# A change to a kernel

A Trainium2 kernel in raw Bass for eight cores. Each change is traced through the code before it is run; then its result is given, and at the end why.

## The inputs

From the reference program:

~~~python
kernel_name = 'mk_prb_d1_jaxref_2048_974eb0'
def setup_inputs(seed: int = 0):
    np.random.seed(seed)
    _w = jnp.asarray
    def _L0_attn_setup():
        import jax, jax.numpy as jnp
        import numpy as np
        NUM_HEADS = 16
        WINDOW = 128
        PERSIST = 16
        key = jax.random.key(seed)
        ks = jax.random.split(key, 6)
        B, S, D, L = (2, 2048, 2048, 512)
        sd = 1.0 / np.sqrt(D)
        sl = 1.0 / np.sqrt(L)
        return {'x': jax.random.normal(ks[0], (B, S, D), dtype=jnp.float32), 'Wq': jax.random.normal(ks[1], (D, D), dtype=jnp.float32) * sd, 'Wkv': jax.random.normal(ks[2], (D, L), dtype=jnp.float32) * sd, 'Wk': jax.random.normal(ks[3], (L, D), dtype=jnp.float32) * sl, 'Wv': jax.random.normal(ks[4], (L, D), dtype=jnp.float32) * sl, 'Wo': jax.random.normal(ks[5], (D, D), dtype=jnp.float32) * sd}
    _L0_attn_in = _L0_attn_setup()
    def _L0_ffn_setup():
        import jax, jax.numpy as jnp
        import numpy as np
        B, S, D, DFF = (4, 4096, 2048, 8192)
        CAPACITY_FACTOR = 0.5
        K = int(CAPACITY_FACTOR * S)
        key = jax.random.key(seed)
        ks = jax.random.split(key, 5)
        hidden_states = jax.random.normal(ks[0], (B, S, D), dtype=jnp.float32)
        router_weight = jax.random.normal(ks[1], (D,), dtype=jnp.float32) * 0.02
        router_bias = jnp.zeros((1,), dtype=jnp.float32)
        w1 = jax.random.normal(ks[2], (D, DFF), dtype=jnp.float32) * (1.0 / np.sqrt(D))
        b1 = jnp.zeros((DFF,), dtype=jnp.float32)
        w2 = jax.random.normal(ks[3], (DFF, D), dtype=jnp.float32) * (1.0 / np.sqrt(DFF))
        b2 = jnp.zeros((D,), dtype=jnp.float32)
        return {'hidden_states': hidden_states, 'router_weight': router_weight, 'router_bias': router_bias, 'w1': w1, 'b1': b1, 'w2': w2, 'b2': b2}
    _L0_ffn_in = _L0_ffn_setup()
    _d = {
        "L0_attn_x": _L0_attn_in["x"],
        "L0_attn_Wq": _L0_attn_in["Wq"],
        "L0_attn_Wkv": _L0_attn_in["Wkv"],
        "L0_attn_Wk": _L0_attn_in["Wk"],
        "L0_attn_Wv": _L0_attn_in["Wv"],
        "L0_attn_Wo": _L0_attn_in["Wo"],
        "L0_ffn_router_weight": _L0_ffn_in["router_weight"],
        "L0_ffn_router_bias": _L0_ffn_in["router_bias"],
        "L0_ffn_w1": _L0_ffn_in["w1"],
        "L0_ffn_b1": _L0_ffn_in["b1"],
        "L0_ffn_w2": _L0_ffn_in["w2"],
        "L0_ffn_b2": _L0_ffn_in["b2"],
    }
    _x0 = _d["L0_attn_x"]
    _d["L0_attn_x"] = jax.random.normal(jax.random.fold_in(jax.random.key(seed), 1), (16, 2048, 2048), dtype=_x0.dtype)
    del _x0
    return _d
~~~

## The kernel

This version passes the check below. Parts that the changes do not touch are left out, as marked.

~~~python
import numpy as np
import ml_dtypes
import concourse.bass as bass
import concourse.mybir as mybir
from concourse.bass_utils import run_bass_kernel_spmd
F32 = mybir.dt.float32
BF16 = mybir.dt.bfloat16
F16 = mybir.dt.float16
AF = mybir.ActivationFunctionType
ALU = mybir.AluOpType
AX = mybir.AxisListType
BF = ml_dtypes.bfloat16
NCORES = 8
BPC = 2
S = 2048
Dm = 2048
DFF = 8192
L = 512
H = 16
HD = 128
PER = 16
BLK = 512
NB = BPC * S // BLK
BPB = S // BLK
NS = BLK // 128
NIT = NS * H
N_IT = NB * NIT
FB = 1024
NFB = BPC * S // FB
FS = FB // 128
NT = BPC * S // 128
SCALE = float(1.0 / np.sqrt(HD))
BIG = 1.0e30
EPS = 1e-5
RT = 8
RS = 12
KS = 6
RB = 6
G_Q, G_KV, G_H = 0, 8, 10
N_GRP = 42
# ... lines 41 to 43 left out
WS_ID = {5: 0, 2: 1, 6: 2, 7: 3, 1: 4}
# ... lines 45 to 47 left out
NG = 4 * NFB
T_WK, T_WV, T_WO = 0, 4, 8
N_TILES = 24
def _build_masks():
    m = np.full((3, 128, 272), BIG, dtype=np.float32)
    r = np.arange(128)[:, None]
    j = np.arange(256)[None, :]
    m[0, :, :256][(j >= 128) & (j <= 128 + r)] = 0.0
    m[1, :, :256][(j <= 15) | ((j >= r + 1) & (j <= r + 128))] = 0.0
    m[2, :, :256][(j >= r + 1) & (j <= r + 128)] = 0.0
    m[2, :, 256:] = 0.0
    return m.astype(BF)
# ... lines 60 to 71 left out
        self.begin, self.end = [], []
# ... lines 73 to 100 left out
    def x_buffer(self, t):
        if t < FS:
            return t
        return (8, 9, 7, 4, 5, 6, 8, 9)[t - FS] if t < 2 * FS else 7
    def x_uses(self, t):
        return [i for i in range(t + 1) if self.x_buffer(i) == self.x_buffer(t)]
    def stored(self, v):
        return sum(self.casts[i] for i in range(v % 2, v + 1, 2))
    def q_stored(self, m):
        return max(p for p, (v, n, tb) in enumerate(self.pos) if tb == m // 2 and n < G_H)
class Second:
    def __init__(self):
        self.units = []
        self.index = {}
        self.ring = []
        self.ring_end = []
        self.ring_period = []
        self.first_tile = {}
        self.parts = {}
# ... lines 120 to 126 left out
        self.base += [(NB - 1, sl, pr) for pr in range(2) for sl in range(4)]
    def tiles(self, p, ids):
        n = len(self.ring)
        self.ring += ids
        self.ring_end += [None] * len(ids)
        self.ring_period += [p] * len(ids)
        return n
    def unit(self, key, engine, n):
        g = len(self.units)
        self.units.append(key)
        self.index[key] = g
        self.first_tile[g] = n
        self.n_evac[engine] += 1
        self.evac.append((engine, self.n_evac[engine]))
        return g
    def period(self, p):
        todo = []
        def out(m, subs):
            for sl in range(4):
                n = self.tiles(p, [T_WO + sl * 4 + r for r in range(4)])
                for s in subs:
                    g = self.unit(("wo", m, sl, s), "V", n)
                    todo.append((g, 0, 2))
                    todo.append((g, 1, 2))
                self.ring_end[n:n + 4] = [len(self.units)] * 4
        if 1 <= p < NB:
            out(p - 1, range(NS))
        if p + 1 < NB:
            for t in range(4):
                n = self.tiles(p, [T_WK + t])
                for j in range(4):
                    todo.append((self.unit(("k", p + 1, t * 4 + j), "A", n), 0, 1))
                self.ring_end[n] = len(self.units)
            for t in range(4):
                n = self.tiles(p, [T_WV + t])
                for s in range(NS):
                    todo.append((self.unit(("v", p + 1, t, s), "V", n), 0, 1))
                self.ring_end[n] = len(self.units)
        if p == NB - 1:
            out(p, (0, 1))
        if p == NB:
            out(p - 1, (2, 3))
        cost = {"wo": 8, "k": 4, "v": 4}
        if 0 <= p < NB:
            total = sum(cost[self.units[g][0]] for g, _, _ in todo)
            self.nslots[p] = NIT
            done = 0
            for part in todo:
                key = self.units[part[0]]
                c = cost[key[0]]
                first = 2 * H + 5 if key[:2] == ("wo", p) else 0
                begin = 2 * H if p == 0 else 0
                l = begin + int((done + c / 2) * (NIT - begin) / total)
                l = max(first, min(NIT - 1, l))
                self.parts.setdefault((p, l), []).append(part)
                done += c
        else:
            first = 0 if p < 0 else 4
            l = first - 1
            for part in todo:
                if part[1] == 0:
                    l += 1
                self.parts.setdefault((p, l), []).append(part)
            self.nslots[p] = l + 2
    def finished(self, slot):
        return [g for g, part, of in self.parts.get(slot, []) if part == of - 1]
def build():
    nc = bass.Bass("TRN2", target_bir_lowering=False)
    F = First()
    P = Second()
    U = P.index
    x_d = nc.dram_tensor("x", [BPC, S, Dm], F32, kind="ExternalInput").ap()
    wq_d = nc.dram_tensor("wq", [Dm, Dm], F32, kind="ExternalInput").ap()
    wkv_d = nc.dram_tensor("wkv", [Dm, L], F32, kind="ExternalInput").ap()
    wk_d = nc.dram_tensor("wk", [L, Dm], F32, kind="ExternalInput").ap()
    wv_d = nc.dram_tensor("wv", [L, Dm], F32, kind="ExternalInput").ap()
    wo_d = nc.dram_tensor("wo", [Dm, Dm], F32, kind="ExternalInput").ap()
    rw_d = nc.dram_tensor("rw", [Dm], F32, kind="ExternalInput").ap()
    rb_d = nc.dram_tensor("rb", [1], F32, kind="ExternalInput").ap()
    w1_d = nc.dram_tensor("w1", [Dm, DFF], F32, kind="ExternalInput").ap()
    b1_d = nc.dram_tensor("b1", [DFF], F32, kind="ExternalInput").ap()
    w2_d = nc.dram_tensor("w2", [DFF, Dm], F32, kind="ExternalInput").ap()
    b2_d = nc.dram_tensor("b2", [Dm], F32, kind="ExternalInput").ap()
    y_d = nc.dram_tensor("y", [BPC, S, Dm], F32, kind="ExternalOutput").ap()
    wt_d = nc.dram_tensor("wt", [N_TILES, 128, 4, 512], BF16).ap()
    w2s_d = nc.dram_tensor("w2s", [4, 7, 2, 2, 128, 4, 512], BF16).ap()
    xnT_d = nc.dram_tensor("xnT_d", [4, 128, 2, 4, 8, 128], F16).ap()
    h_d = nc.dram_tensor("h_d", [NFB, 32, 128, 2048], BF16).ap()
    q_d = nc.dram_tensor("q_d", [NFB, 128, H, 2, BLK], BF16).ap()
    kvl_d = nc.dram_tensor("kvl_d", [NFB, 128, 4, 2, BLK], BF16).ap()
    wr_d = nc.dram_tensor("wr_d", [N_GRP, 128, 2, 8, 256], BF16).ap()
    part_d = nc.dram_tensor("part_d", [NFB, 4, 128, FS, 512], F32).ap()
# ... lines 219 to 222 left out
    def att_source(t):
        if t < T_WV:
            w, r, c = wk_d, 0, t - T_WK
        elif t < T_WO:
            w, r, c = wv_d, 0, t - T_WV
        else:
            w, r, c = wo_d, (t - T_WO) % 4, (t - T_WO) // 4
        return w[r * 512:(r + 1) * 512,
                 c * 512:(c + 1) * 512].rearrange("(c p) n -> p c n", p=128)
    def group_source(n, half):
        if n < G_KV:
            w, c = wq_d, n
        elif n < G_H:
            w, c = wkv_d, n - G_KV
        else:
            w, c = w1_d, n - G_H
        return w[half * 1024:(half + 1) * 1024,
                 c * 256:(c + 1) * 256].rearrange("(c p) n -> p c n", p=128)
    _BASE = 16512
    def A(name, shape, dtype, offset):
        return nc.alloc_sbuf_tensor_at(name, shape, dtype, offset=_BASE + offset)
# ... lines 244 to 298 left out
    p_sb = [A("p_sb%d" % j, [128, 384], BF16, o_s + 768 * j) for j in range(4)]
    pT_sb = [A("pT_sb%d" % j, [128, 384], BF16, o_s + 3072 + 768 * j) for j in range(2)]
    kper = [A("kper%d" % j, [128, H, PER], BF16, o_s + 4608 + 512 * j) for j in range(2)]
    negmax = [A("negmax%d" % j, [128, 1], F32, o_s + 5632 + 32 * j) for j in range(4)]
    rsum = [A("rsum%d" % j, [128, 1], F32, o_s + 5760 + 32 * j) for j in range(4)]
    rinv = [A("rinv%d" % j, [128, 1], F32, o_s + 5888 + 32 * j) for j in range(4)]
    acc = A("acc", [128, 4, FS, 512], F32, o_z)
    hS = [A("hS%d" % j, [128, 8, 512], BF16, o_z + 65536 + 8192 * j) for j in range(2)]
    ring2 = [A("ring2_%d" % j, [128, 4, 512], BF16, o_z + 81920 + 4096 * j) for j in range(RS)]
    hT = [A("hT0", [128, 8, 2, 2, 512], BF16, o_z + 169984),
          A("hT1", [128, 8, 2, 2, 512], BF16, o_z + 131072)]
    base2 = [A("base2_%d" % j, [128, 2, 256], F32, o_s + 2048 * j) for j in range(3)]
    ps_f = [nc.alloc_psum_tensor("ps%d" % j, [128, 512], F32) for j in range(8)]
    ps_d, ps_s, ps_p, ps_o = ps_f[0:4], ps_f[4:6], ps_f[6], ps_f[7]
    def as_bf(ps):
        return ps[:].bitcast(BF16)
    def as_h(ps):
        return ps[:].bitcast(F16)
    def sem(name):
        return nc.alloc_semaphore(name)
    d_id, d_b1, d_mask, d_small = sem("d_id"), sem("d_b1"), sem("d_mask"), sem("d_small")
    v_set, g_zero, t_set, a_set = sem("v_set"), sem("g_zero"), sem("t_set"), sem("a_set")
    l_x = [sem("l_x%d" % j) for j in range(10)]
# ... lines 322 to 335 left out
    l_kvl = [sem("l_kvl%d" % j) for j in range(2)]
# ... lines 337 to 341 left out
    t_pT, a_pT, t_av, a_av = sem("t_pT"), sem("a_pT"), sem("t_av"), sem("a_av")
# ... lines 343 to 348 left out
    def x_rows(t):
        return x_d[t * 128 // S, t * 128 % S:t * 128 % S + 128, :]
    NPOS = len(F.pos)
    NV = len(F.visits)
    def f1_done(p, m):
        return 7 * p + F1_AT[m]
    A5, A2, A12, A21, A22, A11 = range(1, 7)
    V12, VY, V21, VU, V22, V11 = range(1, 7)
    def f1_event(p, i):
        return 6 * p + i
    def f1_bank(p, m):
        return ps_f[(F.slot[p] + F1_BANK[m]) % 8]
    def tr_bank(t, hf):
        return ps_f[(F.tr_slot[t] + hf) % 8]
# ... lines 363 to 376 left out
    def wait_bank_left(e, b):
        n = len(F.owner)
        wait_slot_free(e, max(i for i in range(n - 8, n) if i % 8 == b))
    def wait_results_stored(e, p):
        for j in range(2):
            e.wait_ge(st_h[j], 16 * len(range(j, p + 1, 2)))
    def wait_rows_loaded(e, t):
        e.wait_ge(l_x[F.x_buffer(t)], 16 * len(F.x_uses(t)))
    def wait_all_base_stored(e):
        for j in range(RB):
            e.wait_ge(st_part[j], 16 * len(range(j, len(P.base), RB)))
    evac_sem = {"V": v_d, "A": a_d}
    def wait_unit_evicted(e, g):
        engine, n = P.evac[g]
        e.wait_ge(evac_sem[engine], n)
    def wait_evicted(e, key):
        wait_unit_evicted(e, U[key])
    def wait_tile(e, n):
        e.wait_ge(l_ring[n % RT], 16 * (n // RT + 1))
    def f2_done(G, st, k):
        return 56 * G + 8 * st + k + 1
    def f2_added(G, st, k):
        uses = [F2_USES[m] for m in F2_ORDER]
        return 80 * G + 8 * sum(uses[:st]) + uses[st] * (k + 1)
    def f2_tile(G, st, D, ch):
        return 28 * G + 4 * st + 2 * D + ch
    S_AT = {7: 1, 1: 2, 6: 3, 2: 4, 5: 5}
    S_BUF = {7: 0, 1: 1, 6: 0, 2: 1, 5: 0}
    T_AT = {6: 1, 3: 2, 1: 3, 4: 4, 7: 5}
    WS_AT = {5: 1, 2: 1, 1: 2, 6: 3, 7: 3}
    B_ADD = [((1, 0), (1, 4), (1, 2)), ((0, 1), (1, 3), (1, 5)),
             ((0, 0), (2, 1), (2, 5)), ((1, 1), (2, 2), (3, 3))]
    def base_n(m, sl, s):
        return P.base.index((m, sl, s // 2))
    def slot_k(n):
        return n % KS
    def window(it):
        t = it // NIT % BPB * NS + it % NIT // H
        return t >= 1, t >= 2
    def columns(it):
        back, first = window(it)
        return slice(0 if back else 128, 272 if first else 256)
    def tensor_program(e):
        def setup():
            e.wait_ge(d_id, 48)
            e.wait_ge(d_small, 48)
            e.wait_ge(v_set, 1)
            e.transpose(as_bf(ps_f[0])[:, 0:16], stg_bf[:], id_bf[0:16, 0:16]).then_inc(t_set, 1)
            e.wait_ge(d_b1, 16)
            e.transpose(ps_f[1][:, 0:64], stg_f32[:], id_f32[0:64, 0:64]).then_inc(t_set, 1)
            e.matmul(ps_f[2][:, 0:1], ones_row[:], rb_sb[:], start=True,
                     stop=True).then_inc(t_set, 1)
        def transposes(t):
            e.wait_ge(a_xn, t + 1)
            src = xn0[t % 3] if t < FS else xn
            for hf in range(2):
                a = F.tr_slot[t] + hf
                if a >= 8:
                    wait_slot_free(e, a - 8)
                for c in range(8):
                    i = e.transpose(as_h(tr_bank(t, hf))[:, c * 128:(c + 1) * 128],
                                    src[:, 8 * hf + c, :], id_h[:])
                i.then_inc(t_tr, 1)
        def gate(t):
            e.wait_ge(v_tr, t + 1)
            e.wait_ge(a_tr, t + 1)
            if t == 0:
                e.wait_ge(a_set, 1)
            for c in range(16):
                src = (xr[t // FS][:, t % FS // 4, c // 8, t % 4, c % 8, :] if t < 2 * FS
                       else xnt[:, c // 8, c % 8, :])
                i = e.matmul(tr_bank(t, 0)[:, 0:1], src, rwT[:, c:c + 1],
                             start=(c == 0), stop=(c == 15))
            i.then_inc(t_gate, 1)
# ... lines 451 to 491 left out
        def ffn2(G, st):
# ... lines 493 to 496 left out
            for k in range(8):
                D, s = k // 4, k % 4
                if st > 0:
                    e.wait_ge(v_f2, f2_added(G, st - 1, k))
                elif G > 0:
                    e.wait_ge(v_f2, f2_added(G - 1, 6, k))
                elif k < 4:
                    wait_unit_evicted(e, len(P.units) - 4 + (k - len(P.units)) % 4)
                elif k < 6:
                    e.wait_ge(a_exp, N_IT)
                elif k == 6:
                    e.wait_ge(a_pT, N_IT)
                else:
                    e.wait_ge(a_av, N_IT)
                if k == 0 and st == 0:
                    e.wait_ge(l_hT[G % 2], 16 * (G // 2 + 1))
                if k == 0 and m in S_AT:
                    e.wait_ge(v_S, 5 * G + S_AT[m])
                out = ps_f[k][:].rearrange("p (h n) -> p h n", h=2)
                bias = G % 4 == 0 and m in (4, 3)
                if bias:
# ... lines 518 to 520 left out
                for c in range(8):
                    tile = f2_tile(G, st, D, c // 4)
                    if s == 0 and c % 4 == 0:
                        e.wait_ge(l_ring2[tile % RS], 16 * (tile // RS + 1))
                    i = e.matmul(ps_f[k][:], a[:, c, s * 128:(s + 1) * 128],
                                 ring2[tile % RS][:, c % 4, :],
                                 start=(c == 0 and m not in (6, 7) and not bias), stop=(c == 7),
                                 skip_group_check=m in (6, 7))
                i.then_inc(t_f2, 1)
        def dense(g, part, parts):
            key = P.units[g]
            kind, m = key[0], key[1]
            ps, n = ps_d[g % 4], P.first_tile[g]
            if part == 0:
                if g >= 4:
                    wait_unit_evicted(e, g - 4)
                else:
                    wait_bank_left(e, g)
            if kind == "k":
                j = key[2] % 4
                if j == 0:
                    wait_tile(e, n)
                if key[2] == 0:
                    e.wait_ge(l_kvl[m % 2], 16 * (m // 2 + 1))
                for c in range(4):
                    i = e.matmul(ps[:], ring[n % RT][:, c, j * 128:(j + 1) * 128],
                                 kvlatT[m % 2][:, c, :], start=(c == 0), stop=(c == 3))
            elif kind == "v":
                s = key[3]
                if s == 0:
                    wait_tile(e, n)
                for c in range(4):
                    i = e.matmul(ps[:], kvlatT[m % 2][:, c, s * 128:(s + 1) * 128],
                                 ring[n % RT][:, c, :], start=(c == 0), stop=(c == 3))
            else:
                sl, s = key[2], key[3]
                if sl == 0 and part == 0:
                    e.wait_ge(a_av, m * NIT + (s + 1) * H)
                for c in range(part * 8, part * 8 + 8):
                    if s % 2 == 0 and c % 4 == 0:
                        wait_tile(e, n + c // 4)
                    i = e.matmul(ps[:], qT[m % 2][:, c, s * 128:(s + 1) * 128],
                                 ring[(n + c // 4) % RT][:, c % 4, :],
                                 start=(c == 0), stop=(c == 15))
            if part == parts - 1:
                i.then_inc(t_d, 1)
        def scores(it):
            m, s, h = it // NIT, it % NIT // H, it % H
            b2 = it % 2
            if it % NIT == 0:
                e.wait_ge(l_q[m % 2], 16 * (m // 2 + 1))
                wait_evicted(e, ("k", m, 15))
            if it % (NIT * BPB) == 0:
                e.wait_ge(v_per, 2 * (m // BPB) + 1)
            if it >= 2:
                e.wait_ge(a_exp, it - 1)
            else:
                wait_bank_left(e, 4 + b2)
            back, first = window(it)
            q = qT[m % 2][:, h, s * 128:(s + 1) * 128]
            a, b = slot_k(m * NS + s + KS - 1), slot_k(m * NS + s)
            ps = ps_s[b2]
            if back and a < b:
                i = e.matmul(ps[:, 0:256].rearrange("p (s n) -> p s n", n=128), q,
                             kbuf[:, a:b + 1, h, :], start=True, stop=True)
            else:
                if back:
                    e.matmul(ps[:, 0:128], q, kbuf[:, a, h, :], start=True, stop=True)
                i = e.matmul(ps[:, 128:256], q, kbuf[:, b, h, :], start=True, stop=True)
            if first:
                i = e.matmul(ps[:, 256:272], q, kper[m // BPB][:, h, :],
                             start=True, stop=True)
            i.then_inc(t_sc, 1)
        def transpose_p(it):
            b4 = it % 4
            e.wait_ge(v_p, it + 1)
            if it >= 1:
                e.wait_ge(a_pT, it)
            else:
                wait_bank_left(e, 6)
            back, first = window(it)
            pT = as_bf(ps_p)
            for c in [0] * back + [1] + [2] * first:
                i = e.transpose(pT[:, c * 128:(c + 1) * 128],
                                p_sb[b4][:, c * 128:(c + 1) * 128], id_bf[:])
            i.then_inc(t_pT, 1)
        def attend(it):
            m, s, h = it // NIT, it % NIT // H, it % H
            if it % NIT == 0:
                wait_evicted(e, ("v", m, 3, NS - 1))
            if it % (NIT * BPB) == 0:
                e.wait_ge(v_per, 2 * (m // BPB) + 2)
            e.wait_ge(a_pT, it + 1)
            if it >= 1:
                e.wait_ge(a_av, it)
            else:
                wait_bank_left(e, 7)
            back, first = window(it)
            p = pT_sb[it % 2]
            hs = slice(h * 128, (h + 1) * 128)
            keys = [vbuf[:, slot_k(m * NS + s + KS - 1), hs], vbuf[:, slot_k(m * NS + s), hs],
                    vper[m // BPB][:, hs]]
            seen = [0] * back + [1] + [2] * first
            for c in seen:
                i = e.matmul(ps_o[:, 0:128], keys[c], p[:, c * 128:(c + 1) * 128],
                             start=(c == seen[0]), stop=(c == seen[-1]))
            i.then_inc(t_av, 1)
        setup()
        for t in range(FS):
            transposes(t)
            if t >= 1:
                gate(t - 1)
        gate(FS - 1)
        for p in range(NPOS):
            ffn1(p)
        for p, l in P.slots:
            it = p * NIT + l
            if 0 <= it < N_IT and p >= 0:
                scores(it)
            for g, part, parts in P.parts.get((p, l), []):
                dense(g, part, parts)
            if 0 <= it - 2 < N_IT and p >= 0:
                transpose_p(it - 2)
            if 0 <= it - 3 < N_IT and p >= 0:
                attend(it - 3)
        for G in range(NG):
            for st in range(7):
                ffn2(G, st)
    def vector_program(e):
# ... lines 650 to 652 left out
        def norm_stats(t):
            wait_rows_loaded(e, t)
            src = xs[F.x_buffer(t)]
            for k in range(4):
                e.bn_stats(bnst[t % 2][:, k * 6:(k + 1) * 6],
                           src[:, k * 512:(k + 1) * 512]).then_inc(v_bn, 1)
            e.wait_ge(v_bn, 4 * (t + 1))
            e.bn_aggr(mvar[t % 2][:], bnst[t % 2][:]).then_inc(v_mv, 1)
            e.wait_ge(v_mv, t + 1)
            e.tensor_scalar(vareps[:, t:t + 1], mvar[t % 2][:, 1:2], EPS, None,
                            ALU.add).then_inc(v_var, 1)
        def norm_coef(t):
            e.wait_ge(g_rstd, t + 1)
            e.scalar_tensor_tensor(s1c[:, t:t + 1], mvar[t % 2][:, 0:1], -1.0,
                                   rstd[:, t:t + 1], ALU.mult, ALU.mult).then_inc(v_s, 1)
            e.tensor_scalar(s0c[:, t:t + 1], rstd[:, t:t + 1], 1.0, None,
                            ALU.add).then_inc(v_s, 1)
        def evict_tr(t):
            if t < 2 * FS:
                e.wait_ge(t_tr, 2 * t + 1)
                dst = xr[t // FS][:, t % FS // 4, 0, t % 4, :, :]
            else:
                e.wait_ge(t_tr, 2 * t + 2)
                dst = xnt[:, 0, :, :]
            e.tensor_copy(dst, as_h(tr_bank(t, 0)).rearrange("p (c n) -> p c n", n=128)
                          ).then_inc(v_tr, 1)
        def weight_sum(v, i):
            x, out = wraw[v % 2], wsum[v % 2]
            if i == 0:
                e.wait_ge(l_w[v % 2], 32 * (v // 2 + 1))
                if v >= 2:
                    e.wait_ge(t_f1, f1_done(F.end[v - 2], 7))
                e.tensor_tensor(out[:, 0:2].rearrange("q i c n -> q c i n"),
                                x[:, 0].rearrange("q c (i n) -> q c i n", i=2),
# ... lines 687 to 798 left out
        e.tensor_scalar(gcol[:], tgate[:], 0.5, 0.5, ALU.mult, ALU.add).then_inc(v_gate, 1)
        e.tensor_scalar(ngcol[:], tgate[:], -0.5, -0.5, ALU.mult, ALU.add).then_inc(v_gate, 1)
        def evict(g):
            key = P.units[g]
            kind, m = key[0], key[1]
            ps = ps_d[g % 4]
            e.wait_ge(t_d, g + 1)
            if kind == "v":
                t, s = key[2], key[3]
                if m > 0 and s == 0:
                    e.wait_ge(t_av, (m - 1) * NIT + 2 * H + 4 * t + 4)
                i = e.tensor_copy(vbuf[:, slot_k(m * NS + s), t * 512:(t + 1) * 512], ps[:])
            else:
                sl, s = key[2], key[3]
                n = base_n(m, sl, s)
                e.wait_ge(l_base[n % RB], 16 * (n // RB + 1))
                r = m * NS + s
                i = e.scalar_tensor_tensor(base[n % RB][:, s % 2, :], base[n % RB][:, s % 2, :],
                                           s0c[:, r:r + 1], ps[:], ALU.mult, ALU.add)
            i.then_inc(v_d, 1)
        def persist(b):
            sk = slot_k(b * BPB * NS)
            wait_evicted(e, ("k", b * BPB, 15))
            e.tensor_copy(kper[b][:], kbuf[:, sk, :, 0:PER]).then_inc(v_per, 1)
            wait_evicted(e, ("v", b * BPB, 3, NS - 1))
            e.wait_ge(g_zero, 2)
            e.tensor_copy(vper[b][0:PER, :], vbuf[0:PER, sk, :]).then_inc(v_per, 1)
        def mask_max(it):
            m, s = it // NIT, it % NIT // H
            t = (m % BPB) * NS + s
            cols = columns(it)
            ps = ps_s[it % 2]
            e.wait_ge(t_sc, it + 1)
            e.tensor_tensor_reduce(ps[:, cols], ps[:, cols], masks_sb[:, min(t, 2), cols],
                                   1.0, 3.0e38, ALU.add, ALU.min,
                                   negmax[it % 4][:]).then_inc(v_max, 1)
        def invert(it):
            e.wait_ge(a_exp, it + 1)
            e.reciprocal(rinv[it % 4][:], rsum[it % 4][:]).then_inc(v_inv, 1)
        def normalize(it):
            b4 = it % 4
            e.wait_ge(v_inv, it + 1)
            p = p_sb[b4][:, columns(it)]
            e.tensor_scalar(p, p, rinv[b4][:], None, ALU.mult).then_inc(v_p, 1)
        before = []
        for p, l in P.slots:
            it = p * NIT + l
            if it == 0:
                wait_results_stored(e, NPOS - 1)
                for j in range(4):
                    e.memset(p_sb[j][:, 256:384], 0.0).then_inc(v_set, 1)
                e.wait_ge(d_mask, 48)
            for g in before:
                if P.evac[g][0] == "V":
                    evict(g)
            before = P.finished((p, l))
            if p >= 0 and l == 0 and p % BPB == 0 and p < NB:
                persist(p // BPB)
            if p >= 0 and 0 <= it < N_IT:
                mask_max(it)
            if p >= 0 and 0 <= it - 1 < N_IT:
                invert(it - 1)
            if p >= 0 and 0 <= it - 1 < N_IT:
                normalize(it - 1)
        def hidden_sum(G, m):
            h = hT[G % 2]
            a11, a12, a21, a22 = h[:, :, 0, 0], h[:, :, 1, 0], h[:, :, 0, 1], h[:, :, 1, 1]
            out = hS[S_BUF[m]][:]
            if m == 7:
# ... lines 868 to 870 left out
                else:
                    e.wait_ge(t_d, len(P.units))
                i = e.tensor_tensor(out, a12, a22, ALU.subtract)
            elif m == 1:
                if G > 0:
                    e.wait_ge(t_f2, f2_done(G - 1, F2_ORDER.index(2), 7))
# ... lines 877 to 924 left out
    def scalar_program(e):
        for t in range(1, FS, 2):
            e.dma_start(out=xs[t][:], in_=x_rows(t)).then_inc(l_x[t], 16)
        def setup():
            e.wait_ge(t_set, 1)
            e.copy(rwT[:], as_bf(ps_f[0])[:, 0:16]).then_inc(a_set, 1)
            e.wait_ge(t_set, 2)
            e.copy(b1T[:], ps_f[1][:, 0:64]).then_inc(a_set, 1)
            e.wait_ge(t_set, 3)
            e.activation(out=rbh[:], in_=ps_f[2][:, 0:1], func=AF.Copy,
                         scale=0.5).then_inc(a_set, 1)
# ... lines 936 to 948 left out
        def evict_tr(t):
            e.wait_ge(t_tr, 2 * t + 2)
            dst = (xr[t // FS][:, t % FS // 4, 1, t % 4, :, :] if t < 2 * FS
                   else xnt[:, 1, :, :])
            e.copy(dst, as_h(tr_bank(t, 1)).rearrange("p (c n) -> p c n", n=128)
                   ).then_inc(a_tr, 1)
        def evict_gate(t):
            e.wait_ge(t_gate, t + 1)
            e.copy(tgate[:, t:t + 1], tr_bank(t, 0)[:, 0:1]).then_inc(a_gate, 1)
        def copy_product(p, m):
            e.wait_ge(t_f1, f1_done(p, m))
            if p >= 2:
                e.wait_ge(v_f1, f1_event(p - 2, V11))
            dst = m5c[p % 2] if m == 5 else m2c[p % 2]
            e.copy(dst[:], f1_bank(p, m)[:]).then_inc(a_f1, 1)
        def result(p, i, k):
            v, n, tb = F.pos[p]
# ... lines 966 to 1007 left out
        def evict(g):
            key = P.units[g]
            m, j = key[1], key[2]
            ps = ps_d[g % 4]
            e.wait_ge(t_d, g + 1)
            if m > 0:
                e.wait_ge(t_sc, (m - 1) * NIT + 2 * H + j + 1)
            sk = slot_k(m * NS)
            src = ps[:].rearrange("p (s n) -> p s n", n=128)
            if sk + NS <= KS:
                i = e.copy(kbuf[:, sk:sk + NS, j, :], src)
            else:
                e.copy(kbuf[:, sk:KS, j, :], src[:, 0:KS - sk, :])
                i = e.copy(kbuf[:, 0:sk + NS - KS, j, :], src[:, KS - sk:NS, :])
            i.then_inc(a_d, 1)
        def exponent(it):
            b4 = it % 4
            e.wait_ge(v_max, it + 1)
            if it >= 4:
                e.wait_ge(t_pT, it - 3)
            cols = columns(it)
            if it < 4:
                e.wait_ge(v_set, 7)
            e.activation(out=p_sb[b4][:, cols], in_=ps_s[it % 2][:, cols], func=AF.Exp,
                         bias=negmax[b4][:], scale=-1.0,
                         accum_out=rsum[b4][:]).then_inc(a_exp, 1)
        def copy_pT(it):
            e.wait_ge(t_pT, it + 1)
            if it >= 2:
                e.wait_ge(t_av, it - 1)
            back, first = window(it)
            cols = slice(0 if back else 128, 384 if first else 256)
            e.copy(pT_sb[it % 2][:, cols], as_bf(ps_p)[:, cols]).then_inc(a_pT, 1)
        def copy_out(it):
            m, s, h = it // NIT, it % NIT // H, it % H
            e.wait_ge(t_av, it + 1)
            e.copy(qT[m % 2][:, h, s * 128:(s + 1) * 128],
                   ps_o[:, 0:128]).then_inc(a_av, 1)
        before = []
        for p, l in P.slots:
            it = p * NIT + l
            for g in before:
                if P.evac[g][0] == "A":
                    evict(g)
            before = P.finished((p, l))
            if p >= 0 and 0 <= it < N_IT:
                exponent(it)
            if p >= 0 and 0 <= it - 2 < N_IT:
                copy_pT(it - 2)
            if p >= 0 and 0 <= it - 3 < N_IT:
                copy_out(it - 3)
        def load_hidden(G):
            if G == 1:
                e.wait_ge(t_av, N_IT)
                wait_all_base_stored(e)
            else:
                e.wait_ge(t_f2, f2_done(G - 2, 6, 7))
                e.wait_ge(v_S, 5 * (G - 1))
            e.dma_start(out=hT[G % 2][:].rearrange("p n i k t -> p n (i k t)"),
                        in_=h_d[G // 4, 8 * (G % 4):8 * (G % 4) + 8].rearrange("n p t -> p n t")
                        ).then_inc(l_hT[G % 2], 16)
        def store_rows(fb, i, sl):
            e.wait_ge(v_f2, f2_added(4 * fb + 3, 5 if i else 6, sl // 2 * 4 + 3))
            row = fb * FB + i * 512
            e.dma_start(out=y_d[row // S, row % S:row % S + 512, sl * 512:(sl + 1) * 512]
                        .rearrange("(s p) n -> p s n", p=128),
                        in_=acc[:, sl, 4 * i:4 * i + 4, :]).then_inc(st_y[4 * i + sl], 16)
# ... lines 1075 to 1081 left out
    def sync_program(e):
        def load_rows(t):
            b, uses = F.x_buffer(t), F.x_uses(t)
            if len(uses) > 1:
                e.wait_ge(a_xn, uses[-2] + 1)
            elif b == 9:
                e.wait_ge(t_set, 2)
            e.dma_start(out=xs[b][:], in_=x_rows(t)).then_inc(l_x[b], 16)
        def store_weights(v):
            e.wait_ge(l_w[v % 2], 32 * (v // 2 + 1))
            e.dma_start(out=wr_d[F.visits[v][0]], in_=wraw[v % 2][:]).then_inc(st_wr[v % 2], 16)
        def store_transposed(t):
            e.wait_ge(v_tr, t + 1)
            e.wait_ge(a_tr, t + 1)
            hf, s = (t - 2 * FS) // 4, t % 4
            e.dma_start(out=xnT_d[hf][:, :, s].rearrange("p h c n -> p h (c n)"),
                        in_=xnt[:].rearrange("p h c n -> p h (c n)")).then_inc(st_xnT, 16)
        def load_tokens(tb):
            e.wait_ge(t_f1, f1_done(F.final_of[tb - 2], 7))
            e.wait_ge(st_xnT, 16 * 2 * FS)
            for hf in range(2):
                e.dma_start(out=xr[tb % 2][:, hf], in_=xnT_d[2 * (tb - 2) + hf]
                            ).then_inc(l_xr[tb % 2], 16)
        def store_w2(u):
            Q, n = u // 8, u % 8
            e.wait_ge(v_w2, 3 * (u + 1))
            dst = w2s_d[Q, :, :, n // 4, :, n % 4, :]
            e.dma_start(out=dst[0:5].rearrange("m d p n -> p m d n"),
                        in_=w2sum[:].rearrange("p m (d h) n -> p m d (h n)", d=2)
                        ).then_inc(st_w2, 16)
            for k in range(2):
                for D in range(2):
                    e.dma_start(out=dst[5 + k, D].rearrange("p (h n) -> p h n", h=2),
                                in_=w2raw[:, k, 2 * D:2 * D + 2, k, :]).then_inc(st_w2, 16)
        def store_result(p):
            v, n, tb = F.pos[p]
            e.wait_ge(a_f1, f1_event(p, A11))
            if n >= G_H:
                dst = h_d[tb, n - G_H]
            elif n >= G_KV:
                j = 2 * (n - G_KV)
                dst = kvl_d[tb, :, j:j + 2].rearrange("p i k t -> p (i k t)")
            else:
                dst = q_d[tb, :, 2 * n:2 * n + 2].rearrange("p i k t -> p (i k t)")
            e.dma_start(out=dst, in_=hst[p % 2][:].rearrange("p i k t -> p (i k t)")
                        ).then_inc(st_h[p % 2], 16)
# ... lines 1128 to 1154 left out
        def load_queries(m):
            if m >= 2:
                e.wait_ge(t_d, U["wo", m - 2, 3, NS - 1] + 1)
            e.dma_start(out=qT[m % 2][:], in_=q_d[m // 2, :, :, m % 2, :]).then_inc(l_q[m % 2], 16)
        def load_latent(m):
            if m >= 2:
                e.wait_ge(t_d, U["v", m - 2, 3, NS - 1] + 1)
            e.dma_start(out=kvlatT[m % 2][:], in_=kvl_d[m // 2, :, :, m % 2, :]).then_inc(l_kvl[m % 2], 16)
        def load_tile(n):
            if n >= RT:
                e.wait_ge(t_d, P.ring_end[n - RT])
            e.dma_start(out=ring[n % RT][:], in_=wt_d[P.ring[n]]).then_inc(l_ring[n % RT], 16)
        def load_operand(n):
            G, i = n // 28, n % 28
            if n >= RS:
                G0, i0 = (n - RS) // 28, (n - RS) % 28
                e.wait_ge(t_f2, f2_done(G0, i0 // 4, i0 // 2 % 2 * 4 + 3))
            st, D, ch = i // 4, i // 2 % 2, i % 2
            e.dma_start(out=ring2[n % RS][:],
                        in_=w2s_d[G % 4, W2_ID[F2_ORDER[st]], D, ch]
                        ).then_inc(l_ring2[n % RS], 16)
        e.wait_ge(t_f1, f1_done(F.final_of[2], 7))
        wait_results_stored(e, F.q_stored(NB - 1))
        e.wait_ge(c_att, 16 * N_TILES)
        load_latent(0)
# ... lines 1180 to 1186 left out
        for n in range(RT, len(P.ring)):
# ... lines 1188 to 1199 left out
            load_tile(n)
        e.wait_ge(t_av, N_IT)
        for n in range(28 * NG):
            load_operand(n)
        for j in range(8):
            e.wait_ge(st_y[j], 16 * NFB)
    def gpsimd_program(e):
# ... lines 1207 to 1211 left out
        def inverse_std(t):
            e.wait_ge(v_var, t + 1)
            e.tensor_tensor(rstd[:, t:t + 1], vareps[:, t:t + 1], mhalf[:],
                            ALU.pow).then_inc(g_rstd, 1)
        def load_group(v):
            n = F.visits[v][0]
            if v >= 2:
                e.wait_ge(v_ws, 3 * (v - 1))
                e.wait_ge(t_f1, f1_done(F.end[v - 2], 4))
                e.wait_ge(st_wr[v % 2], 16 * F.stored(v - 2))
            for half in range(2):
                src = group_source(n, half) if F.casts[v] else wr_d[n][:, half]
                e.dma_start(out=wraw[v % 2][:, half], in_=src).then_inc(l_w[v % 2], 16)
        def load_w2(u):
            if u == 0:
                e.wait_ge(a_xn, 2 * FS)
            else:
                e.wait_ge(v_w2, 3 * u)
                e.wait_ge(st_w2, 80 * u)
            e.dma_start(out=w2raw[:].rearrange("p i l j n -> p i (l j n)"),
                        in_=w2_d[256 * u:256 * (u + 1), :].rearrange("(i p) n -> p i n", p=128)
                        ).then_inc(l_w2, 16)
# ... lines 1234 to 1256 left out
        def load_base(n):
            m, sl, pr = P.base[n]
            if n >= RB:
                e.wait_ge(st_part[n % RB], 16 * (n // RB))
            r = (m % BPB) * BLK + pr * 256
            e.dma_start(out=base[n % RB][:],
                        in_=x_d[m // BPB, r:r + 256, sl * 512:(sl + 1) * 512]
                        .rearrange("(s p) n -> p s n", p=128)).then_inc(l_base[n % RB], 16)
        def store_part(n):
            m, sl, pr = P.base[n]
            s = m % 2 * NS + pr * 2
            wait_evicted(e, ("wo", m, sl, pr * 2 + 1))
            e.dma_start(out=part_d[m // 2, sl][:, s:s + 2, :],
                        in_=base[n % RB][:]).then_inc(st_part[n % RB], 16)
# ... lines 1271 to 1276 left out
        def load_base2(n):
            fb, b, k = n // 32, n // 8 % 4, n % 8
            (i, j), _, _ = B_ADD[b]
            if n >= 3:
                e.wait_ge(g_base, n - 2)
            else:
                e.wait_ge(a_pT, N_IT)
                e.wait_ge(t_av, N_IT)
            D, u = k // 4, i * 4 + k % 4
            e.dma_start(out=base2[n % 3][:],
                        in_=part_d[fb, 2 * D:2 * D + 2, :, u, j * 256:(j + 1) * 256]
                        .rearrange("l p n -> p l n")).then_inc(l_base2[n % 3], 16)
        def add_base2(n):
            fb, b, k = n // 32, n // 8 % 4, n % 8
            (i, j), (Q, m), _ = B_ADD[b]
            D, u = k // 4, i * 4 + k % 4
            e.wait_ge(l_base2[n % 3], 16 * (n // 3 + 1))
            e.wait_ge(v_f2, f2_added(4 * fb + Q, F2_ORDER.index(m), k))
            out = acc[:, 2 * D:2 * D + 2, u, j * 256:(j + 1) * 256]
            e.tensor_tensor(out, out, base2[n % 3][:], ALU.add).then_inc(g_base, 1)
# ... lines 1297 to 1305 left out
        def _(e):
            tensor_program(e)
        @block.vector
        def _(e):
            vector_program(e)
        @block.scalar
        def _(e):
            scalar_program(e)
        @block.sync
        def _(e):
            sync_program(e)
        @block.gpsimd
        def _(e):
            gpsimd_program(e)
    mybir.codegen_inst_isa_subclasses(nc)
    return nc
_NC_CACHE = {}
# ... lines 1323 to 1368 left out
~~~

## The check

Each version is built for the chip and then run in the instruction-level simulator with its race detector on. The run must end, and the outputs must be finite and agree with the reference within bounds. A version can fail by a data race, a semaphore race, a deadlock, NaN or inf, wrong values, a read of memory that it has not written, or a refusal by the build. The simulator fills memory that was never written with NaN and refuses most reads of bytes that still belong to an earlier tile. The race detector takes semaphore waits and drains, with what follows from them, as order. Queue order serves between TensorE's matmuls and transposes, except in the row-tile case below; on another engine it does not order a compute instruction's write after an earlier compute instruction's read, whatever the distance. It also counts as data races, when nothing orders them, two engines on one PSUM bank and 32-partition quadrant, reads included; two matmuls from different row tiles of one tiling mode into one bank and quadrant; and two Pool instructions in which different Q7 cores both read or both write the same 16 partitions, the cores being counted from each operand's start partition. A wait on an engine's compute instruction covers its earlier compute instructions. Most reads of SBUF or PSUM bytes last written under another tensor's name are refused, padding included.

## Change 1, to the kernel above

~~~diff
--- before.py
+++ after.py
@@ -151,35 +151,58 @@
                 self.ring_end[n:n + 4] = [len(self.units)] * 4
         if 1 <= p < NB:
             out(p - 1, range(NS))
-        if p + 1 < NB:
+        def keys(m, t):
+            n = self.tiles(p, [T_WK + t])
+            for j in range(4):
+                todo.append((self.unit(("k", m, t * 4 + j), "A", n), 0, 1))
+            self.ring_end[n] = len(self.units)
+        def values(m, t, subs):
+            n = self.tiles(p, [T_WV + t])
+            for s in subs:
+                todo.append((self.unit(("v", m, t, s), "V", n), 0, 1))
+            self.ring_end[n] = len(self.units)
+        spans = []
+        if p == -1:
+            keys(0, 0)
+            values(0, 0, range(NS))
+        elif p == 0:
+            for t in range(1, 4):
+                keys(0, t)
+                values(0, t, range(NS))
+            spans.append((len(todo), 0, 12))
             for t in range(4):
-                n = self.tiles(p, [T_WK + t])
-                for j in range(4):
-                    todo.append((self.unit(("k", p + 1, t * 4 + j), "A", n), 0, 1))
-                self.ring_end[n] = len(self.units)
+                values(1, t, (0, 1))
+            spans.append((len(todo), 12, 2 * H))
             for t in range(4):
-                n = self.tiles(p, [T_WV + t])
-                for s in range(NS):
-                    todo.append((self.unit(("v", p + 1, t, s), "V", n), 0, 1))
-                self.ring_end[n] = len(self.units)
+                keys(1, t)
+            for t in range(4):
+                values(1, t, (2, 3))
+            spans.append((len(todo), 2 * H, NIT))
+        elif p + 1 < NB:
+            for t in range(4):
+                keys(p + 1, t)
+            for t in range(4):
+                values(p + 1, t, range(NS))
         if p == NB - 1:
             out(p, (0, 1))
         if p == NB:
             out(p - 1, (2, 3))
         cost = {"wo": 8, "k": 4, "v": 4}
         if 0 <= p < NB:
-            total = sum(cost[self.units[g][0]] for g, _, _ in todo)
             self.nslots[p] = NIT
-            done = 0
-            for part in todo:
-                key = self.units[part[0]]
-                c = cost[key[0]]
-                first = 2 * H + 5 if key[:2] == ("wo", p) else 0
-                begin = 2 * H if p == 0 else 0
-                l = begin + int((done + c / 2) * (NIT - begin) / total)
-                l = max(first, min(NIT - 1, l))
-                self.parts.setdefault((p, l), []).append(part)
-                done += c
+            i = 0
+            for upto, begin, end in spans or [(len(todo), 0, NIT)]:
+                total = sum(cost[self.units[g][0]] for g, _, _ in todo[i:upto])
+                done = 0
+                for part in todo[i:upto]:
+                    key = self.units[part[0]]
+                    c = cost[key[0]]
+                    first = 2 * H + 5 if key[:2] == ("wo", p) else 0
+                    l = begin + int((done + c / 2) * (end - begin) / total)
+                    l = max(first, min(NIT - 1, l))
+                    self.parts.setdefault((p, l), []).append(part)
+                    done += c
+                i = upto
         else:
             first = 0 if p < 0 else 4
             l = first - 1
@@ -309,7 +332,7 @@
           A("hT1", [128, 8, 2, 2, 512], BF16, o_z + 131072)]
     base2 = [A("base2_%d" % j, [128, 2, 256], F32, o_s + 2048 * j) for j in range(3)]
     ps_f = [nc.alloc_psum_tensor("ps%d" % j, [128, 512], F32) for j in range(8)]
-    ps_d, ps_s, ps_p, ps_o = ps_f[0:4], ps_f[4:6], ps_f[6], ps_f[7]
+    ps_d, ps_s, ps_o = ps_f[0:4], ps_f[4:6], ps_f[6:8]
     def as_bf(ps):
         return ps[:].bitcast(BF16)
     def as_h(ps):
@@ -413,6 +436,10 @@
     def window(it):
         t = it // NIT % BPB * NS + it % NIT // H
         return t >= 1, t >= 2
+    def pT_part(it):
+        return as_bf(ps_o[it % 2])[:, 0:384]
+    def out_part(it):
+        return ps_o[it % 2][:, 256:384]
     def columns(it):
         back, first = window(it)
         return slice(0 if back else 128, 272 if first else 256)
@@ -504,8 +531,6 @@
                     wait_unit_evicted(e, len(P.units) - 4 + (k - len(P.units)) % 4)
                 elif k < 6:
                     e.wait_ge(a_exp, N_IT)
-                elif k == 6:
-                    e.wait_ge(a_pT, N_IT)
                 else:
                     e.wait_ge(a_av, N_IT)
                 if k == 0 and st == 0:
@@ -547,8 +572,10 @@
                                  kvlatT[m % 2][:, c, :], start=(c == 0), stop=(c == 3))
             elif kind == "v":
                 s = key[3]
-                if s == 0:
+                if s % 2 == 0:
                     wait_tile(e, n)
+                if key[2] == 0 and s == 0:
+                    e.wait_ge(l_kvl[m % 2], 16 * (m // 2 + 1))
                 for c in range(4):
                     i = e.matmul(ps[:], kvlatT[m % 2][:, c, s * 128:(s + 1) * 128],
                                  ring[n % RT][:, c, :], start=(c == 0), stop=(c == 3))
@@ -569,8 +596,11 @@
             b2 = it % 2
             if it % NIT == 0:
                 e.wait_ge(l_q[m % 2], 16 * (m // 2 + 1))
+            if it < H:
+                wait_evicted(e, ("k", 0, h))
+            elif it % NIT == 0:
                 wait_evicted(e, ("k", m, 15))
-            if it % (NIT * BPB) == 0:
+            if it % (NIT * BPB) == 2 * H:
                 e.wait_ge(v_per, 2 * (m // BPB) + 1)
             if it >= 2:
                 e.wait_ge(a_exp, it - 1)
@@ -594,27 +624,25 @@
         def transpose_p(it):
             b4 = it % 4
             e.wait_ge(v_p, it + 1)
-            if it >= 1:
-                e.wait_ge(a_pT, it)
-            else:
-                wait_bank_left(e, 6)
+            if it >= 2:
+                e.wait_ge(a_av, it - 1)
+            else:
+                wait_bank_left(e, 6 + it)
             back, first = window(it)
-            pT = as_bf(ps_p)
+            pT = pT_part(it)
             for c in [0] * back + [1] + [2] * first:
                 i = e.transpose(pT[:, c * 128:(c + 1) * 128],
                                 p_sb[b4][:, c * 128:(c + 1) * 128], id_bf[:])
             i.then_inc(t_pT, 1)
         def attend(it):
             m, s, h = it // NIT, it % NIT // H, it % H
-            if it % NIT == 0:
+            if it < H:
+                wait_evicted(e, ("v", 0, h // 4, NS - 1))
+            elif it % NIT == 0:
                 wait_evicted(e, ("v", m, 3, NS - 1))
-            if it % (NIT * BPB) == 0:
+            if it % (NIT * BPB) == 2 * H:
                 e.wait_ge(v_per, 2 * (m // BPB) + 2)
             e.wait_ge(a_pT, it + 1)
-            if it >= 1:
-                e.wait_ge(a_av, it)
-            else:
-                wait_bank_left(e, 7)
             back, first = window(it)
             p = pT_sb[it % 2]
             hs = slice(h * 128, (h + 1) * 128)
@@ -622,7 +650,7 @@
                     vper[m // BPB][:, hs]]
             seen = [0] * back + [1] + [2] * first
             for c in seen:
-                i = e.matmul(ps_o[:, 0:128], keys[c], p[:, c * 128:(c + 1) * 128],
+                i = e.matmul(out_part(it), keys[c], p[:, c * 128:(c + 1) * 128],
                              start=(c == seen[0]), stop=(c == seen[-1]))
             i.then_inc(t_av, 1)
         setup()
@@ -805,7 +833,7 @@
             e.wait_ge(t_d, g + 1)
             if kind == "v":
                 t, s = key[2], key[3]
-                if m > 0 and s == 0:
+                if m > 0 and s == (2 if m == 1 else 0):
                     e.wait_ge(t_av, (m - 1) * NIT + 2 * H + 4 * t + 4)
                 i = e.tensor_copy(vbuf[:, slot_k(m * NS + s), t * 512:(t + 1) * 512], ps[:])
             else:
@@ -852,7 +880,7 @@
                 if P.evac[g][0] == "V":
                     evict(g)
             before = P.finished((p, l))
-            if p >= 0 and l == 0 and p % BPB == 0 and p < NB:
+            if p >= 0 and l == H + 4 and p % BPB == 0 and p < NB:
                 persist(p // BPB)
             if p >= 0 and 0 <= it < N_IT:
                 mask_max(it)
@@ -1037,12 +1065,12 @@
                 e.wait_ge(t_av, it - 1)
             back, first = window(it)
             cols = slice(0 if back else 128, 384 if first else 256)
-            e.copy(pT_sb[it % 2][:, cols], as_bf(ps_p)[:, cols]).then_inc(a_pT, 1)
+            e.copy(pT_sb[it % 2][:, cols], pT_part(it)[:, cols]).then_inc(a_pT, 1)
         def copy_out(it):
             m, s, h = it // NIT, it % NIT // H, it % H
             e.wait_ge(t_av, it + 1)
             e.copy(qT[m % 2][:, h, s * 128:(s + 1) * 128],
-                   ps_o[:, 0:128]).then_inc(a_av, 1)
+                   out_part(it)).then_inc(a_av, 1)
         before = []
         for p, l in P.slots:
             it = p * NIT + l
~~~

### Trace

1. Hunks in order.
 - `period`: adds `keys`, `values` and `spans`. Period -1 makes only K tile 0 and V tile 0. Period 0 makes K/V tiles 1..3 of block 0, then V of block 1 for s=0,1, then K of block 1, then V for s=2,3.
 - PSUM: `ps_o` becomes banks 6 and 7, `ps_p` goes; `pT_part` and `out_part` are new.
 - `ffn2`: k=6 now waits on `a_av`.
 - `dense`: tile wait at even s; `l_kvl` wait for the first V unit.
 - `scores` and `attend`: per-head waits while `it < H`; `v_per` waits at local 2H; the `a_av` wait leaves `attend`.
 - `transpose_p`: waits `a_av >= it-1` or `wait_bank_left(e, 6 + it)`.
 - Vector `evict`: block 1 waits at s==2. `persist` moves to l == H+4 = 20. The ScalarE copies use the new slices.

2. PSUM bytes. `as_bf(...)[:, 0:384]` covers bytes 0..767 and `ps_o[..][:, 256:384]` as fp32 covers 1024..1535, both in a 2048-byte bank, so data is disjoint. Does the transpose damage an open sum? The Trainium skill's PSUM page says a 2-byte transpose clears the bank's bits. `attend(it)` begins with `start=True` after `transpose_p(it)`; the transpose issued just before it in the slot is `transpose_p(it+1)`, in the other bank. No transpose falls between its matmuls. Transpose blocks are 128 wide at 256-byte offsets, so every pair is an aligned word.

3. Bank exclusivity for bank 6, it=0,2. PE `transpose_p(0)` runs after `wait_bank_left(6)`. ScalarE `copy_pT(0)` waits `t_pT>=1`. `attend(0)` waits `a_pT>=1`. `copy_out(0)` waits `t_av>=1`. `transpose_p(2)` waits `a_av>=1`, so `copy_out(0)` is done. For it=1, bank 7 has `wait_bank_left(7)`, then `transpose_p(3)` waits `a_av>=2`. The chain is strictly alternating, the last trip it=511 alike. The `a_av` wait dropped from `attend(it)` is implied by the wait in `transpose_p(it)`, earlier on the same queue.

4. Cycles? In slot l PE issues scores(l), transpose_p(l-2), attend(l-3). `transpose_p(l-2)` wants `copy_out(l-4)`, which needs `attend(l-4)`, PE's slot l-1. ScalarE's slot l-1 holds exponent(l-1), copy_pT(l-3), copy_out(l-4). exponent(l-1) needs scores(l-1), and copy_pT(l-3) needs transpose_p(l-3) from PE slot l-1. All lie behind PE, so it proceeds. `pT_sb[it%2]` is still guarded by `t_av >= it-1`.

5. Span one: 24 units over 12 slots, l = int((i+0.5)/2). K tile 1 is i=0..3 at slots 0,0,1,1; V tile 1 at 2,2,3,3; K tile 2 at 4,4,5,5; V tile 2 at 6,6,7,7; K tile 3 at 8,8,9,9; V tile 3 at 10,10,11,11. scores(4) needs k4: matmul in slot 0, evicted in ScalarE slot 1. scores(8) needs slot 4, scores(12) needs slot 8. attend(4) is in slot 7 and needs slot 3; attend(12) is in slot 15 and needs slot 11, evicted in 12. Each is met. Later sub-blocks follow the waits of it=15 on k15 and v(0,3,3).

6. `dense` waits for unit g-4. At two units per slot this is slot l-2, evicted in slot l-1, where the evac comes first and needs only `t_d`. The preceding slot l-2 of ScalarE and VectorE depends on PE slots up to l-2. It closes.

7. Span two: l = 12+int(2.5i+1.25) = 13,15,18,20,23,25,28,30. These write `vbuf` slots 4 and 5, since `slot_k(4)`=4 and `slot_k(5)`=5. Block 0 uses slots 0..3, so no attention read conflicts. Could earlier-phase bytes lie there? VectorE has passed `wait_results_stored(e, NPOS - 1)` at it 0, and the `t_d` wait brings PE's `a_exp` waits with it, so PE and ScalarE work of the first phase is finished. The SBUF layout is left out, so other tenants cannot be checked.

8. Span three: K units at 32+int((i+0.5)*4/3): i=0 at 32, i=15 at 52. ScalarE evicts k0 in slot 33 and waits `t_sc>=33`, met by scores(32). k15 waits 48. V(1,0,2) is i=16 at slot 54; its evict waits `t_av>=36`, and t=3 waits 48, from attend(47) in slot 50. s=2 writes slot 0, s=3 writes slot 1. Slot 1 is last read by sub-block 2, heads 4t..4t+3, ending at it 35+4t. The wait covers it, and s=3 follows s=2 on VectorE.

9. `persist(0)` at slot 20 waits k15 (slot 9) and v(0,3,3) (evicted slot 12), both before it. Readers of `kper`/`vper` begin at window `first`, t>=2, local it 32, exactly where the `v_per` waits now stand. Is the VectorE read of `vbuf` slot 0 ordered before VectorE's later write? Queue order would not serve, but `t_av>=36` implies attend(32), which waited `v_per>=2`. For K, `t_sc>=33` implies scores(32), which waited `v_per>=1`. `persist(1)` in period 4 reads slot 16%6=4; block 5 overwrites it only after t_sc>=289 or t_av>=292, both past it 288 with its `v_per` waits.

10. Ring. Period -1 has 2 tiles, period 0 has 18. Tiles 0..7 are K0,V0,K1,V1,K2,V2,K3,V3, so the first RT=8 loads supply all of block 0. Tile 8 waits `ring_end[0]`=4. Even if `load_latent(2)` were issued there, its wait for v(0,3,3) needs only tiles 0..7. Units with s=(2,3) have a separate tile, and s==2 waits for it through `s % 2 == 0`. V(1,0,0) is now the first user of `kvlatT[1]` and has its own `l_kvl` wait. Keys of `unit` remain unique.

11. The placing of `load_latent(1)` and `load_queries(1)` is in left-out `sync_program` lines. A trigger comparing `ring_period[n]` with `ring_period[n-1]` from n=8 would once have fired at 8 and now not. Those lines are not shown; no guess.

12. Tail: `ffn2` k=6 and 7 wait `a_av>=512`, which covers both banks, pT copies included, as `copy_out(511)` follows `copy_pT(511)`. `load_base2` still waits `a_pT` and `t_av`. `load_hidden(1)` waits all stored bases, which imply the last `wo` and so every `copy_out`.

13. Weighing: nothing printed fails. The riskiest new access is `attend` into `out_part(it)` in a bank shared with the pT copy, closed by `e.wait_ge(a_pT, it + 1)` together with `a_av, it - 1` in `transpose_p`. The remaining doubt is the unseen ring-load triggers and the layout. The forecast is a pass.

Verdict before the run: it passes the check (chance of passing: 80 in 100).

### Result

The version passed the check. It also gave the right result on a Trainium2 chip.

## Why change 1 passed

A near version failed with a data race:

~~~text
PsumBankConflict: PSUM bank conflict (core 0): Activation READ(ps6) and the earlier PE WRITE(ps6) both use PSUM bank 6, partitions 0-31, and nothing orders them: the earlier instruction is PE instruction #10505 and engine Activation is only synchronized with PE instructions through #10495.
Prior Instruction I-12786 :  PE Matmult out=[dt.bfloat16@ps6_set+640:[[1024, 128], [1, 128]]] in=[dt.bfloat16@id_bf_sb_43_set:[[128, 128], [1, 128]], dt.bfloat16@p_sb1_127_set+128:[[384, 128], [1, 128]]] start_tensor_calc=True stop_tensor_calc=True is_transpose=True tile_size=(128, 128) tile_position=(0, 0)  update:S[t_pT]++1
[cut]
~~~

From that version to this one (the hunks that bear on the fault; one other is left out):

~~~diff
--- before.py
+++ after.py
@@ -333,5 +333,5 @@
     base2 = [A("base2_%d" % j, [128, 2, 256], F32, o_s + 2048 * j) for j in range(3)]
     ps_f = [nc.alloc_psum_tensor("ps%d" % j, [128, 512], F32) for j in range(8)]
-    ps_d, ps_s, ps_p, ps_o = ps_f[0:4], ps_f[4:6], ps_f[6], ps_f[7]
+    ps_d, ps_s, ps_o = ps_f[0:4], ps_f[4:6], ps_f[6:8]
     def as_bf(ps):
         return ps[:].bitcast(BF16)
@@ -437,8 +437,8 @@
         t = it // NIT % BPB * NS + it % NIT // H
         return t >= 1, t >= 2
-    def pT_half(it):
-        return as_bf(ps_p)[:, it % 2 * 512:it % 2 * 512 + 384]
-    def out_half(it):
-        return ps_o[:, it % 2 * 128:it % 2 * 128 + 128]
+    def pT_part(it):
+        return as_bf(ps_o[it % 2])[:, 0:384]
+    def out_part(it):
+        return ps_o[it % 2][:, 256:384]
     def columns(it):
         back, first = window(it)
@@ -628,9 +626,9 @@
             e.wait_ge(v_p, it + 1)
             if it >= 2:
-                e.wait_ge(a_pT, it - 1)
-            else:
-                wait_bank_left(e, 6)
+                e.wait_ge(a_av, it - 1)
+            else:
+                wait_bank_left(e, 6 + it)
             back, first = window(it)
-            pT = pT_half(it)
+            pT = pT_part(it)
             for c in [0] * back + [1] + [2] * first:
                 i = e.transpose(pT[:, c * 128:(c + 1) * 128],
@@ -646,8 +644,4 @@
                 e.wait_ge(v_per, 2 * (m // BPB) + 2)
             e.wait_ge(a_pT, it + 1)
-            if it >= 2:
-                e.wait_ge(a_av, it - 1)
-            else:
-                wait_bank_left(e, 7)
             back, first = window(it)
             p = pT_sb[it % 2]
@@ -657,5 +651,5 @@
             seen = [0] * back + [1] + [2] * first
             for c in seen:
-                i = e.matmul(out_half(it), keys[c], p[:, c * 128:(c + 1) * 128],
+                i = e.matmul(out_part(it), keys[c], p[:, c * 128:(c + 1) * 128],
                              start=(c == seen[0]), stop=(c == seen[-1]))
             i.then_inc(t_av, 1)
@@ -1072,10 +1066,10 @@
             back, first = window(it)
             cols = slice(0 if back else 128, 384 if first else 256)
-            e.copy(pT_sb[it % 2][:, cols], pT_half(it)[:, cols]).then_inc(a_pT, 1)
+            e.copy(pT_sb[it % 2][:, cols], pT_part(it)[:, cols]).then_inc(a_pT, 1)
         def copy_out(it):
             m, s, h = it // NIT, it % NIT // H, it % H
             e.wait_ge(t_av, it + 1)
             e.copy(qT[m % 2][:, h, s * 128:(s + 1) * 128],
-                   out_half(it)).then_inc(a_av, 1)
+                   out_part(it)).then_inc(a_av, 1)
         before = []
         for p, l in P.slots:
~~~

Attention for successive `it` runs overlapped, so one bank could be written by TensorE while ScalarE reads it. The deciding rule is in the check's text and the PSUM skill page: two engines on one bank and quadrant collide, whatever the columns.

Here `pT_part(it)` and `out_part(it)` both lie in `ps_o[it % 2]`. `transpose_p(it)` first meets `e.wait_ge(a_av, it - 1)`. That count is posted by `copy_out(it-2)`, the last ScalarE read of the bank, and it covers the earlier `copy_pT(it-2)`. Inside one `it`, the waits on `t_pT`, `a_pT` and `t_av` alternate the engines. `copy_pT(it-1)` reads the other bank.

The near version split by columns: `as_bf(ps_p)[:, it % 2 * 512:...]`, both halves in bank 6, with `e.wait_ge(a_pT, it - 1)`. That admits `transpose_p(it)` while `copy_pT(it-1)` reads. The message fits: the write at `ps6_set+640` is 512 + 128, the odd half, from `p_sb1`. The ScalarE read of `ps6` is not synchronised with #10505, only through #10495. The reader is likely `copy_pT` of the preceding even `it`; the message does not name it. `out_half` in bank 7 had the same flaw between `attend(it)` and `copy_out(it-1)`, by the code; no message shows it.

The trace in hindsight. The forecast was right. Step 3 decided it, tracing the alternation of TensorE and ScalarE on banks 6 and 7. One sentence in it is false: the `a_av` wait dropped from `attend(it)` "is implied by the wait in `transpose_p(it)`". The dropped wait was `a_av >= it`; the new one is only `a_av >= it-1`. It suffices because `copy_out(it-1)` reads the other bank.

The slot counts of steps 5, 7 and 8, the counts 289 and 292 of step 9 and the 2 and 18 tiles of step 10 recount correctly. Step 7's layout and step 11's load triggers rested on left-out lines; the passing run settles both for this version.

To carry over. When PSUM results of overlapping iterations are double-buffered between TensorE and ScalarE, check that the two buffers lie in different banks, and that the wait before a bank's next write covers the last read of every buffer in that bank.
